# A change to a kernel

A Trainium2 kernel in raw Bass. Each change is traced through the code before it is run; then its result is given, and at the end why.

## The inputs

From the reference program:

~~~python
kernel_name = 'mk_metaformer_d1_conv_nchw256_r2_0886f8'
~~~

The reference program's inputs, by name, type and shape:

~~~text
x: float32 [16, 128, 32, 32]
L0_conv_w_qkv: float32 [768, 128]
L0_conv_w_out: float32 [128, 256]
L0_conv_b_out: float32 [128]
L0_ffn_Wr: float32 [128, 8]
L0_ffn_br: float32 [8]
L0_ffn_W1: float32 [8, 128, 128]
L0_ffn_b1: float32 [8, 128]
L0_ffn_g1: float32 [8, 128]
L0_ffn_be1: float32 [8, 128]
L0_ffn_m1: float32 [8, 128]
L0_ffn_v1: float32 [8, 128]
L0_ffn_W2: float32 [8, 128, 128]
L0_ffn_b2: float32 [8, 128]
L0_ffn_g2: float32 [8, 128]
L0_ffn_be2: float32 [8, 128]
L0_ffn_m2: float32 [8, 128]
L0_ffn_v2: float32 [8, 128]
L0_ffn_Wo: float32 [8, 128, 128]
L0_ffn_bo: float32 [8, 128]
~~~

## The kernel

This version passes the check below. Parts that the changes do not touch are left out, as marked.

~~~python
from contextlib import ExitStack
import numpy as np
import concourse.bass as bass
from concourse import mybir
F32 = mybir.dt.float32
F32R = mybir.dt.float32r
ALU = mybir.AluOpType
ACT = mybir.ActivationFunctionType
AX = mybir.AxisListType
IMAGES, C, SIDE = 16, 128, 32
PIXELS = SIDE * SIDE
CHUNKS = PIXELS // 128
HEADS, HEAD_DIM = 8, 32
LATENT = HEADS * HEAD_DIM
EXPERTS, HIDDEN = 8, 128
BANK = 512
LN_C_EPS, LN_T_EPS, BN_EPS = 1e-6, 1e-5, 1e-3
G1, V1, B1, M1, BE1, G2, V2, B2, M2, BE2 = range(10)
S1, T1, S2 = range(3)
MINUS_HALF, BN_EPS_K, ONE_C, MINUS_ONE = range(4)
CONSTANTS = {MINUS_HALF: -0.5, BN_EPS_K: BN_EPS, ONE_C: 1.0 / C, MINUS_ONE: -1.0}
TWO_MEAN, DIFFERENCE, SQUARES, BETWEEN, MINUS_MEAN, WITHIN, VARIANCE, RSTD, SHIFT = range(9)
def wait(engine, semaphore, count):
    if not isinstance(count, int) or count > 0:
        engine.wait_ge(semaphore, count)
def at(t, n):
    return isinstance(t, int) and t == n
def metaformer_kernel(nc, x, w_qkv, w_out, b_out, Wr, br, W1, W2, Wo, small, bo, ident_in, heads_in, out):
    SLOTS = IMAGES * EXPERTS
    L3_LAG = 4
    RING = 4
    SPREAD = 2
    BRIDGED = 4
    x1_dram = nc.dram_tensor("x1_scratch", [IMAGES, C, PIXELS], F32, kind="Internal").ap()
    xn2_dram = nc.dram_tensor("xn2_scratch", [IMAGES, C, PIXELS], F32, kind="Internal").ap()
    route_dram = nc.dram_tensor("route_scratch", [EXPERTS, PIXELS], F32, kind="Internal").ap()
    with ExitStack() as ctx:
        def sb(name, shape, dt=F32):
            return ctx.enter_context(nc.sbuf_tensor(name, shape, dt))
        def sem(name):
            return ctx.enter_context(nc.semaphore(name))
        psum = ctx.enter_context(nc.psum_tensor("psum", [128, 8, BANK], F32))
        def banks(first, n):
            return psum[:, first:first + n, :].rearrange("p b n -> p (b n)")
        w_hi = sb("w_hi", [128, 3, EXPERTS, 128], F32R)
# ... lines 46 to 56 left out
        def as_tokens(n):
            return route_all[:, n].rearrange("p (n c) -> p n c", n=CHUNKS)
# ... lines 59 to 90 left out
        mT_hi = sb("mT_hi", [C, C], F32R)
        mT_lo = sb("mT_lo", [C, C], F32R)
        xn2T = sb("xn2T", [128, CHUNKS, C])
        xn2 = [sb(f"xn2_{p}", [C, PIXELS]) for p in range(2)]
        st = [sb(f"st{k}", [128, CHUNKS, 6]) for k in range(2)]
        ln = [sb(f"ln{k}", [128, 9, CHUNKS]) for k in range(2)]
        p_tok, p_chan, p_k, p_e, p_g = banks(0, 2), banks(2, 2), banks(4, 2), banks(6, 1), banks(7, 1)
# ... lines 98 to 101 left out
        in_loaded = [sem(f"in_loaded{p}") for p in range(2)]
        res_loaded = [sem(f"res_loaded{p}") for p in range(2)]
        x1_stored = [sem(f"x1_stored{p}") for p in range(2)]
        xn2_stored = [sem(f"xn2_stored{p}") for p in range(2)]
        const_set = sem("const_set")
        wT_done, wk_hi_done, wT_moved = sem("wT_done"), sem("wk_hi_done"), sem("wT_moved")
        bn_step, cols_done, bcast_done, scaled = sem("bn_step"), sem("cols_done"), sem("bcast_done"), sem("scaled")
        shift_done, w1_shifted, w_hi_done, w_split = sem("shift_done"), sem("w1_shifted"), sem("w_hi_done"), sem("w_split")
        k_done, ctx_done, tx_done, y_done = sem("k_done"), sem("ctx_done"), sem("tx_done"), sem("y_done")
        m_done, mx_done, e_done, g_done = sem("m_done"), sem("mx_done"), sem("e_done"), sem("g_done")
        xnt_done, x1t_done, xn2t_done = sem("xnt_done"), sem("x1t_done"), sem("xn2t_done")
        xn2_moved, exp_done, m_hi_done = sem("xn2_moved"), sem("exp_done"), sem("m_hi_done")
        e_moved, xn_hi_done = sem("e_moved"), sem("xn_hi_done")
        copy1_done, copy2_done = sem("copy1_done"), sem("copy2_done")
        g_moved, max_done, negmax_done, ctx_moved = sem("g_moved"), sem("max_done"), sem("negmax_done"), sem("ctx_moved")
        rsum_done, y_moved, stats1_done, m_lo_done = sem("rsum_done"), sem("y_moved"), sem("stats1_done"), sem("m_lo_done")
        x1_done, xn_lo_done, stats2_done, norm2_first = sem("x1_done"), sem("xn_lo_done"), sem("stats2_done"), sem("norm2_first")
# ... lines 119 to 124 left out
        ln_done = [sem(f"ln_done{k}") for k in range(2)]
        norm1_done, norm2_last, feat_done = sem("norm1_done"), sem("norm2_last"), sem("feat_done")
        def rounds(engine, step):
            def valid(t):
                return dict(s=t + 2 < IMAGES, a=0 <= t + 1 < IMAGES, b=0 <= t < IMAGES, c=0 <= t - 1 < IMAGES,
                            f=0 <= t - 2 < IMAGES, d=0 <= t - 3 < IMAGES)
            for t in range(-2, 5):
                step(t, t % 2, **valid(t))
            with engine.Fori(0, (IMAGES - 8) // 2) as i:
                for t in (5, 6):
                    step(2 * i + t, t % 2, s=True, a=True, b=True, c=True, f=True, d=True)
            for t in range(IMAGES - 3, IMAGES):
                step(t, t % 2, **valid(t))
        def x1_tokens(image):
            return xT if at(image, IMAGES - 1) else x1T
        def norm1_split(image):
            return 5 if at(image, 0) else 0
        def norm2_split(image):
            return 5 if isinstance(image, int) and image >= IMAGES - 3 else 3
        def last_round(step, t):
            step(t, t % 2, s=False, a=False, b=False, c=t == IMAGES, f=t <= IMAGES + 1, d=True)
# ... lines 146 to 155 left out
        xs_in = [sb(f"xs_in{p}", [C, PIXELS]) for p in range(2)]
# ... lines 157 to 166 left out
        xs_loaded = [sem(f"xs_loaded{p}") for p in range(2)]
# ... lines 168 to 171 left out
        turned, feat_moved, logits_done, step_done = sem("turned"), sem("feat_moved"), sem("logits_done"), sem("step_done")
# ... lines 173 to 181 left out
        def slots(engine, slot):
            period = 2 * EXPERTS
            first = L3_LAG + EXPERTS
            for s in range(BRIDGED, first):
                slot(s, s, s // EXPERTS)
            trips = (SLOTS - first) // period
            with engine.Fori(0, trips) as i:
                for k in range(first, first + period):
                    slot(period * i + k, k % period, 2 * i + k // EXPERTS)
            for s in range(first + trips * period, SLOTS + L3_LAG):
                slot(s, s % period, s // EXPERTS)
        def exists(s):
            return not isinstance(s, int) or 0 <= s < SLOTS
        block = ctx.enter_context(nc.Block())
        @block.sync
        def _(sp):
# ... lines 198 to 207 left out
            sp.dma_start(br_sb[:], br).then_inc(expert_w, 16)
            for k, w in enumerate((W1, W2, Wo)):
                sp.dma_start(w_raw[:, k], w.rearrange("e c h -> c e h")).then_inc(expert_w, 16)
            def step(t, p, s, a, b, c, f, d):
                q = 1 - p
                if not isinstance(t, int) or -1 <= t < IMAGES - 3:
                    sp.wait_ge(tx_done, t + 2)
                    sp.dma_start(x_in[q], x[t + 3]).then_inc(in_loaded[q], 16)
                if at(t, IMAGES - 2):
                    for r in range(2):
                        sp.wait_ge(xn2_stored[r], 16)
                        sp.dma_start(xs_in[r][:], xn2_dram[r]).then_inc(xs_loaded[r], 16)
                if b:
                    if not isinstance(t, int) or t >= 2:
                        sp.wait_ge(x1t_done, t - 1)
                        sp.wait_ge(x1_stored[p], 8 * t - 8 * p)
                    sp.dma_start(x_res[p][:], x[t]).then_inc(res_loaded[p], 16)
                if d:
                    sp.wait_ge(xn2_moved, t - 2)
                    sp.dma_start(xn2_dram[t - 3], xn2[q][:]).then_inc(xn2_stored[q], 16)
                if c:
                    sp.wait_ge(x1_done, t)
                    sp.dma_start(x1_dram[t - 1], x_res[q][:]).then_inc(x1_stored[q], 16)
            rounds(sp, step)
            for t in range(IMAGES, IMAGES + 3):
# ... lines 233 to 236 left out
            for e in range(SPREAD, EXPERTS):
                sp.dma_start(route_all[:, e, :], route_dram[e:e + 1, :].to_broadcast([128, PIXELS])).then_inc(route_loaded[e], 16)
            for p in range(2):
                sp.wait_ge(x1_stored[p], 16 * (IMAGES // 2))
                sp.wait_ge(xn2_stored[p], 16 * (IMAGES // 2))
                sp.wait_ge(x1t_done, IMAGES)
                sp.dma_start(x_res[p][:], x1_dram[p]).then_inc(x1_loaded[p], 16)
            def load(b, p):
                sp.wait_ge(xs_lo_done, b - 1)
                sp.wait_ge(xs_hi_done, b - 1)
                sp.dma_start(xs_in[p][:], xn2_dram[b]).then_inc(xs_loaded[p], 16)
                sp.wait_ge(out_done, b - 1)
                sp.dma_start(out[b - 2], x_res[p][:]).then_inc(out_stored[p], 16)
                sp.wait_ge(out_stored[p], 8 * b - 8 * p)
                sp.dma_start(x_res[p][:], x1_dram[b]).then_inc(x1_loaded[p], 16)
            with sp.Fori(0, IMAGES // 2 - 1) as i:
                for p in range(2):
# ... lines 254 to 264 left out
        def _(pe):
            pe.wait_ge(ident_loaded, 16)
            def step(t, p, s, a, b, c, f, d):
# ... lines 268 to 282 left out
                    else:
                        pe.wait_ge(copy2_done, t - 2)
                    turn(p_tok, lambda n: x_res[p][:, 128 * n:128 * (n + 1)]).then_inc(x1t_done, 1)
                if d:
                    pe.wait_ge(norm2_first, t - 2)
                    pe.wait_ge(norm2_last, t - 2)
                    wait(pe, xn2_moved, t - 3)
                    turn(p_chan, lambda n: xn2T[:, n, :]).then_inc(xn2t_done, 1)
                if c:
                    pe.wait_ge(ctx_moved, t)
# ... lines 293 to 297 left out
                if at(t, IMAGES):
                    pe.wait_ge(exp_done, 2 * IMAGES)
                    layer1(0, 0, 0)
                if c:
# ... lines 302 to 323 left out
                    mm.then_inc(wT_done, 1)
                if c:
                    pe.wait_ge(m_lo_done, t)
                    wait(pe, xn2_moved, t - 2)
                    for n in range(2):
                        px = slice(BANK * n, BANK * (n + 1))
                        pe.matmul(p_chan[:, px], mT_hi[:], xn_hi[q][:, px], start=True, stop=False)
# ... lines 331 to 353 left out
            def spread_scales(dst, col):
                for e in range(EXPERTS):
                    mm = pe.transpose(dst[:, 128 * e:128 * (e + 1)], cols[:, col, e:e + 1].to_broadcast([128, 128]), ident[:])
                mm.then_inc(bcast_done, 1)
            def shift_weights():
                pe.wait_ge(scaled, 2)
                for e in range(EXPERTS):
                    pe.matmul(p_late[:, 128 * e:128 * (e + 1)], minus_mean[:], w_raw[:, 0, e, :], start=True, stop=False)
                    mm = pe.matmul(p_late[:, 128 * e:128 * (e + 1)], cols[:, T1, e:e + 1].to_broadcast([128, 128]), ident[:],
                                   start=False, stop=True)
                mm.then_inc(shift_done, 1)
            def shifts_through_wo():
                pe.wait_ge(t2_ready, 1)
                for e in range(EXPERTS):
                    mm = pe.matmul(p_g[0:EXPERTS, 256:384], t2_diag[:].rearrange("p e f -> p (e f)")[:, 8 * e:8 * (e + 1)],
                                   w_raw[:, 2, e, :], start=e == 0, stop=e == EXPERTS - 1)
                mm.then_inc(wo_t2_done, 1)
            def turn(dst, chunk):
                return turn_part(dst, 128, chunk)
            def turn_part(dst, rows, chunk):
                for n in range(CHUNKS):
                    mm = pe.transpose(dst[0:rows, 128 * n:128 * (n + 1)], chunk(n), ident[:])
                return mm
            def k_half(t, p, j):
                half = slice(128 * j, 128 * (j + 1))
                if j == 0:
                    pe.wait_ge(xn_lo_done, t + 1)
                wait(pe, exp_done, 2 * t + j)
                for n in range(2):
                    px = slice(BANK * n, BANK * (n + 1))
                    for w, xs in ((wkT_hi, xn_hi), (wkT_lo, xn_hi), (wkT_hi, xn_lo)):
                        mm = pe.matmul(p_k[:, px], w[:, half], xs[p][:, px],
                                       start=w is wkT_hi and xs is xn_hi, stop=xs is xn_lo)
                    mm.then_inc(k_done, 1)
            def turn_e(t, j, h):
                if h == 0:
                    pe.wait_ge(exp_done, 2 * t + j + 1)
                if isinstance(t, int) and t == j == h == 0:
                    pe.wait_ge(w1_shifted, 1)
                wait(pe, e_moved, 4 * t + 2 * j + h)
                for n in range(4):
                    chunk = 4 * h + n
                    mm = pe.transpose(p_e[:, 128 * n:128 * (n + 1)], ek[j][:, 128 * chunk:128 * (chunk + 1)], ident[:])
                mm.then_inc(e_done, 1)
            def add_g(t, p, j, h):
                pe.wait_ge(e_moved, 4 * t + 2 * j + h + 1)
                if isinstance(t, int) and t == j == h == 0:
                    pe.wait_ge(bo_full_done, 1)
                for n in range(4):
                    chunk = 4 * h + n
                    mm = pe.matmul(p_g[:, 128 * j:128 * (j + 1)], xnT[p][:, chunk, :], ekT[j][:, chunk, :],
                                   start=chunk == 0, stop=chunk == CHUNKS - 1)
                if (j, h) == (1, 1):
                    mm.then_inc(g_done, 1)
            def layer(dst, which, e, hi, lo, first, last):
                for w, part in ((w_hi, hi), (w_lo, hi), (w_hi, lo)):
                    for n in range(2):
                        px = slice(BANK * n, BANK * (n + 1))
                        mm = pe.matmul(dst[:, px], w[:, which, e, :], part[:, px],
                                       start=first and w is w_hi and part is hi, stop=last and part is lo, skip_group_check=True)
                return mm
            def layer1(s, k, image):
                e, p = k % EXPERTS, k // EXPERTS
                if e == 0:
                    pe.wait_ge(xs_lo_done, image + 1)
                wait(pe, h1_lo_done, s - 1)
                layer(z1[k % 2], 0, e, xs_hi[p], xs_lo[p], True, True).then_inc(l1_done, 1)
            def layer2(s, k):
                pe.wait_ge(h1_lo_done, s + 1)
                if isinstance(s, int) and s <= 2:
                    wait(pe, z2_moved, s)
                else:
                    pe.wait_ge(h2w_done, s)
                layer(z2, 1, k % EXPERTS, h1_hi[k % 2], h1_lo[k % 2], True, True).then_inc(l2_done, 1)
# ... lines 428 to 448 left out
            layer2(0, 0)
            layer1(2, 2, 0)
            pe.wait_ge(feat_done, IMAGES - 1)
            pe.wait_ge(xn2_moved, IMAGES - 1)
            turn(p_chan, lambda n: feat[:, n, :]).then_inc(turned, 1)
            pe.wait_ge(feat_most_moved, 1)
            last_round(step, IMAGES + 2)
            layer2(1, 1)
            pe.wait_ge(h1_lo_done, 3)
            pe.wait_ge(feat_moved, 1)
            for n in range(CHUNKS):
                mm = pe.matmul(z1[0][:, EXPERTS * n:EXPERTS * (n + 1)], featT[:, 128 * n:128 * (n + 1)], wr_sb[:], start=True, stop=True)
            mm.then_inc(logits_done, 1)
            layer1(3, 3, 0)
            pe.wait_ge(xn2_moved, IMAGES)
            pe.wait_ge(route_done, 1)
            turn_part(y, EXPERTS, lambda n: route[:, n, :]).then_inc(routeT_done, 1)
            turn(z1[0], lambda n: route[:, n, 0:1].to_broadcast([128, 128])).then_inc(spread, 1)
            layer2(2, 2)
            pe.wait_ge(routeT_moved, 1)
            turn(y, lambda n: route[:, n, 1:2].to_broadcast([128, 128])).then_inc(spread, 1)
            pe.wait_ge(spread_moved[1], 1)
            for n in range(2):
                mm = pe.matmul(y[:, BANK * n:BANK * (n + 1)], bo_full[:], routeT[:, BANK * n:BANK * (n + 1)], start=True, stop=True)
            mm.then_inc(bias_done, 1)
            pe.wait_ge(spread_moved[0], 1)
            def slot(s, k, image):
                if exists(s):
                    layer1(s, k, image)
                if exists(s - 1):
                    layer2(s - 1, k - 1)
                if exists(s - L3_LAG):
                    layer3(s, k, image)
            slots(pe, slot)
        @block.scalar
        def _(act):
            def expert_weights_high(k):
                nc.scalar.copy(w_hi[:, k].rearrange("p e h -> p (e h)"),
                               w_raw[:, k].rearrange("p e h -> p (e h)")).then_inc(w_hi_done, 1)
            def step(t, p, s, a, b, c, f, d):
                q = 1 - p
                if at(t, -1):
                    act.wait_ge(expert_w, 6 * 16)
                    expert_weights_high(2)
                if at(t, 0):
                    act.wait_ge(scaled, 2)
                    expert_weights_high(1)
                if c:
                    act.wait_ge(g_done, t)
                    wait(act, ctx_done, t - 1)
                    nc.scalar.copy(gT[:], p_g[:, 0:LATENT]).then_inc(g_moved, 1)
                if b:
                    exp_half(t, p, 0)
                if at(t, 0):
                    act.wait_ge(w1_shifted, 1)
                    expert_weights_high(0)
                if f:
                    act.wait_ge(x1t_done, t - 1)
                    if x1_tokens(t - 2) is x1T:
                        wait(act, norm2_first, t - 2)
                        wait(act, norm2_last, t - 2)
                    else:
                        act.wait_ge(norm1_done, IMAGES)
                    nc.scalar.copy(x1_tokens(t - 2)[:], p_tok).then_inc(copy2_done, 1)
                if d:
                    act.wait_ge(xn2t_done, t - 2)
                    if not isinstance(t, int) or t >= 5:
                        act.wait_ge(xn2_stored[q], 8 * t - 24 - 8 * q)
                    nc.scalar.activation(xn2[q][:], p_chan, ACT.Copy, bias=1.0).then_inc(xn2_moved, 1)
                if c:
                    act.wait_ge(m_done, t)
                    wait(act, mx_done, t - 1)
                    nc.scalar.copy(mT_hi[:], p_g[:, 256:384]).then_inc(m_hi_done, 1)
                if b:
                    move_e(t, 0, 0)
                    exp_half(t, p, 1)
                if s:
                    act.wait_ge(tx_done, t + 3)
                    wait(act, norm1_done, t + 2)
                    if at(t, -1):
                        act.wait_ge(norm1_first, 1)
                    nc.scalar.copy(xT[:], p_tok).then_inc(copy1_done, 1)
                if at(t, -2):
                    act.wait_ge(wT_done, 1)
                    nc.scalar.copy(wkT_hi[:], p_chan[:, 0:LATENT]).then_inc(wk_hi_done, 1)
                if at(t, IMAGES - 1):
                    act.wait_ge(xs_loaded[0], 16)
                    nc.scalar.copy(xs_hi[0][:], xs_in[0][:]).then_inc(xs_hi_done, 1)
                if b:
                    move_e(t, 0, 1)
                    move_e(t, 1, 0)
                if a:
                    act.wait_ge(xnt_done, t + 2)
                    wait(act, mx_done, t)
                    nc.scalar.copy(xn_hi[q][:], p_chan).then_inc(xn_hi_done, 1)
                if b:
                    move_e(t, 1, 1)
            def move_e(t, j, h):
                act.wait_ge(e_done, 4 * t + 2 * j + h + 1)
                wait(act, g_done, t)
                nc.scalar.copy(ekT[j][:, 4 * h:4 * h + 4, :].rearrange("p n d -> p (n d)"), p_e).then_inc(e_moved, 1)
            def exp_half(t, p, j):
                act.wait_ge(negmax_done, 2 * t + j + 1)
                wait(act, e_done, 4 * t + 2 * j - 2)
                if j == 0:
                    wait(act, rsum_done, t - 1)
                nc.scalar.activation(ek[j], p_k, ACT.Exp, bias=negmax[:, j:j + 1],
                                     accum_out=sums[p][:, j:j + 1]).then_inc(exp_done, 1)
            def h1_high(s, k):
                r = k % 2
                act.wait_ge(l1_done, s + 1)
                wait(act, l2_done, s - 1)
                nc.scalar.activation(h1_hi[r][:], z1[r], ACT.Relu).then_inc(h1_hi_done, 1)
            def z2_out(s):
                act.wait_ge(l2_done, s + 1)
                nc.scalar.copy(z2_early[s][:], z2).then_inc(z2_moved, 1)
            def h2_high(s, k):
                r = k % RING
                act.wait_ge(h2w_done, s + 1)
                wait(act, l3_done, s - RING + 1)
                nc.scalar.copy(h2_hi[r][:], h2w[r]).then_inc(h2_hi_done, 1)
# ... lines 570 to 575 left out
            act.wait_ge(turned, 1)
            nc.scalar.mul(feat_most[:], p_chan, 1.0 / IMAGES).then_inc(feat_most_moved, 1)
            h1_high(2, 2)
            act.wait_ge(feat_moved, 1)
            last_round(step, IMAGES + 2)
            z2_out(1)
            act.wait_ge(step_done, 3)
# ... lines 583 to 594 left out
            def slot(s, k, image):
                if exists(s):
                    h1_high(s, k)
                if exists(s - 2):
                    h2_high(s - 2, k - 2)
                if k % EXPERTS == 4 and exists(s + EXPERTS):
                    p = 1 - k // EXPERTS
                    act.wait_ge(xs_loaded[p], 8 * image + (16 if p else 24))
                    wait(act, l1_done, s - 4)
                    nc.scalar.copy(xs_hi[p][:], xs_in[p][:]).then_inc(xs_hi_done, 1)
            slots(act, slot)
        @block.vector
        def _(dve):
            flat = [w_raw[:, k].rearrange("p e h -> p (e h)") for k in range(3)]
            def low_part(k, count):
                dve.wait_ge(w_hi_done, count)
                nc.vector.tensor_tensor(w_lo[:, k].rearrange("p e h -> p (e h)"), flat[k],
                                        w_hi[:, k].rearrange("p e h -> p (e h)").bitcast(F32), ALU.subtract).then_inc(w_split, 1)
            def step(t, p, s, a, b, c, f, d):
                q = 1 - p
                if at(t, -1):
                    dve.wait_ge(ln_done[0], 1)
                    for n in range(norm1_split(0)):
                        ins = nc.vector.tensor_scalar(xnT[0][:, n, :], xT[:, n, :], ln[0][:, RSTD, n:n + 1],
# ... lines 619 to 621 left out
                    for k, scales in enumerate((p_k, p_late)):
                        dve.wait_ge(bcast_done, k + 1)
                        nc.vector.tensor_tensor(flat[k], flat[k], scales, ALU.mult).then_inc(scaled, 1)
                if d:
                    dve.wait_ge(ln_done[1], t - 2)
                    wait(dve, xn2t_done, t - 3)
                    wait(dve, feat_done, t - 3)
                    for n in range(norm2_split(t - 3)):
                        ins = nc.vector.tensor_scalar(xn2T[:, n, :], x1_tokens(t - 3)[:, n, :], ln[1][:, RSTD, n:n + 1],
                                                      ln[1][:, SHIFT, n:n + 1], ALU.mult, ALU.add)
                    ins.then_inc(norm2_first, 1)
                if at(t, IMAGES + 1):
                    h1_low(0, 0)
                if b:
                    head_max(t, 0)
                if at(t, 0):
# ... lines 638 to 640 left out
                    dve.wait_ge(scaled, 1)
                    nc.vector.tensor_tensor(flat[0], flat[0], p_late, ALU.add).then_inc(w1_shifted, 1)
                if c:
                    dve.wait_ge(ctx_done, t)
# ... lines 645 to 670 left out
                if c:
                    dve.wait_ge(mx_done, t)
                    dve.wait_ge(res_loaded[q], 8 * t + (0 if q else 8))
                    nc.vector.scalar_tensor_tensor(out=x_res[q][:], in0=p_chan, scalar=bout_sb[:, 0:1], in1=x_res[q][:],
                                                   op0=ALU.add, op1=ALU.add).then_inc(x1_done, 1)
                if f and b:
                    statistics(1, t - 2, LN_T_EPS)
                if s and b:
                    halves(0, xT, t + 2)
                if a:
                    dve.wait_ge(xn_hi_done, t + 2)
                    nc.vector.tensor_tensor(xn_lo[q][:], p_chan, xn_hi[q][:].bitcast(F32), ALU.subtract).then_inc(xn_lo_done, 1)
                if s and not b:
                    halves(0, xT, t + 2)
                if s:
                    statistics(0, t + 2, LN_C_EPS)
                if at(t, 0):
                    low_part(0, 3)
                if at(t, -2):
                    dve.wait_ge(wk_hi_done, 1)
                    nc.vector.tensor_tensor(wkT_lo[:], p_chan[:, 0:LATENT], wkT_hi[:].bitcast(F32), ALU.subtract)
                    nc.vector.tensor_copy(wvT[:], p_chan[:, LATENT:2 * LATENT])
                    nc.vector.tensor_copy(woutT[:].rearrange("p j c -> p (j c)"), p_chan[:, BANK:BANK + LATENT]).then_inc(wT_moved, 1)
            def halves(k, tokens, image):
                dve.wait_ge((copy1_done, copy2_done)[k], image + 1)
                for n in range(CHUNKS):
                    ins = nc.vector.bn_stats(st[k][:, n, :], tokens[:, n, :])
                ins.then_inc(stats_done[k], 1)
            def statistics(k, image, eps):
                h, o = st[k], ln[k]
                dve.wait_ge(stats_done[k], image + 1)
                wait(dve, ln_done[k], image)
                nc.vector.tensor_tensor(o[:, TWO_MEAN], h[:, :, 1], h[:, :, 4], ALU.add)
                nc.vector.tensor_tensor(o[:, DIFFERENCE], h[:, :, 1], h[:, :, 4], ALU.subtract)
                nc.vector.tensor_tensor(o[:, SQUARES], h[:, :, 2], h[:, :, 5], ALU.add).then_inc(sums_done[k], 1)
                dve.wait_ge(sums_done[k], image + 1)
                nc.vector.scalar_tensor_tensor(out=o[:, BETWEEN], in0=o[:, DIFFERENCE], scalar=0.25, in1=o[:, DIFFERENCE],
                                               op0=ALU.mult, op1=ALU.mult)
                nc.vector.tensor_scalar(o[:, MINUS_MEAN], o[:, TWO_MEAN], -0.5, None, ALU.mult)
                nc.vector.tensor_scalar(o[:, WITHIN], o[:, SQUARES], 1.0 / C, eps, ALU.mult, ALU.add).then_inc(terms_done[k], 1)
                dve.wait_ge(terms_done[k], image + 1)
                nc.vector.tensor_tensor(o[:, VARIANCE], o[:, WITHIN], o[:, BETWEEN], ALU.add).then_inc(var_done[k], 1)
            def head_max(t, j):
                for n in range(2):
                    dve.wait_ge(k_done, 4 * t + 2 * j + n + 1)
                    nc.vector.tensor_reduce(rawmax[:, j, n:n + 1], p_k[:, BANK * n:BANK * (n + 1)], AX.X, ALU.max).then_inc(max_done, 1)
                dve.wait_ge(max_done, 4 * t + 2 * j + 2)
                wait(dve, exp_done, 2 * t + j - 1)
                nc.vector.tensor_scalar(negmax[:, j:j + 1], rawmax[:, j, 0:1], rawmax[:, j, 1:2], -1.0,
                                        ALU.max, ALU.mult).then_inc(negmax_done, 1)
            def h1_low(s, k):
                r = k % 2
                dve.wait_ge(h1_hi_done, s + 1)
                nc.vector.scalar_tensor_tensor(out=h1_lo[r][:], in0=z1[r], scalar=0.0, in1=h1_hi[r][:].bitcast(F32),
                                               op0=ALU.max, op1=ALU.subtract).then_inc(h1_lo_done, 1)
            def weigh(s, k):
                e = k % EXPERTS
                z = z2
                if isinstance(s, int) and s < 2:
                    dve.wait_ge(z2_moved, s + 1)
                    z = z2_early[s][:]
                else:
                    dve.wait_ge(l2_done, s + 1)
                if isinstance(s, int) and s < EXPERTS:
                    dve.wait_ge(*((spread_moved[s], 1) if s < SPREAD else (route_loaded[s], 16)))
                wait(dve, h2_hi_done, s - RING + 1)
                wait(dve, h2_lo_done, s - RING + 1)
                nc.vector.scalar_tensor_tensor(out=h2w[k % RING], in0=z, scalar=minus_t2[:, e:e + 1], in1=route_all[:, e, :],
                                               op0=ALU.max, op1=ALU.mult).then_inc(h2w_done, 1)
            def finish(b, p):
                dve.wait_ge(l3_done, EXPERTS * (b + 1))
                dve.wait_ge(x1_biased, b + 1)
                nc.vector.tensor_tensor(x_res[p][:], y, x_res[p][:], ALU.add).then_inc(out_done, 1)
            rounds(dve, step)
            last_round(step, IMAGES)
            last_round(step, IMAGES + 1)
            h1_low(1, 1)
            last_round(step, IMAGES + 2)
            h1_low(2, 2)
            dve.wait_ge(xn2t_done, IMAGES)
            dve.wait_ge(feat_most_moved, 1)
            nc.vector.scalar_tensor_tensor(out=featT, in0=p_chan, scalar=1.0 / IMAGES, in1=feat_most[:],
                                           op0=ALU.mult, op1=ALU.add).then_inc(feat_moved, 1)
            dve.wait_ge(logits_done, 1)
            nc.vector.tensor_tensor(logits[:], z1[0][:, 0:CHUNKS * EXPERTS].rearrange("p (n e) -> p n e", e=EXPERTS),
                                    br_sb[:].unsqueeze(1).to_broadcast([128, CHUNKS, EXPERTS]), ALU.add).then_inc(step_done, 1)
            dve.wait_ge(step_done, 1)
            nc.vector.tensor_reduce(top[:], logits[:], AX.X, ALU.max).then_inc(step_done, 1)
# ... lines 759 to 761 left out
            dve.wait_ge(grown_done, 1)
            nc.vector.tensor_reduce(total[:], grown[:], AX.X, ALU.add).then_inc(step_done, 1)
            dve.wait_ge(step_done, 4)
            nc.vector.reciprocal(share[:], total[:]).then_inc(step_done, 1)
            dve.wait_ge(step_done, 5)
            nc.vector.tensor_tensor(route[:], grown[:], share[:].unsqueeze(2).to_broadcast([128, CHUNKS, EXPERTS]),
                                    ALU.mult).then_inc(route_done, 1)
            h1_low(3, 3)
            weigh(0, 0)
            weigh(1, 1)
            weigh(2, 2)
            def slot(s, k, image):
                if k % EXPERTS == L3_LAG and exists(s - EXPERTS):
                    finish(image - 1, 1 - k // EXPERTS)
                if exists(s):
                    h1_low(s, k)
                if exists(s - 1):
                    weigh(s - 1, k - 1)
            slots(dve, slot)
            dve.wait_ge(x1_biased, IMAGES)
            for n in range(2):
                dve.wait_ge(l3_done, SLOTS + n)
                px = slice(BANK * n, BANK * (n + 1))
                nc.vector.tensor_tensor(x_res[1][:, px], y[:, px], x_res[1][:, px], ALU.add).then_inc(last_done, 1)
        @block.gpsimd
        def _(pool):
# ... lines 788 to 790 left out
            for k, value in CONSTANTS.items():
                nc.gpsimd.memset(const[:, k], value).then_inc(const_set, 1)
            pool.wait_ge(const_set, 3 + len(CONSTANTS))
            steps = [0]
            def bn(ins):
                steps[0] += 1
                ins.then_inc(bn_step, 1)
                pool.wait_ge(bn_step, steps[0])
            pool.wait_ge(small_loaded, 16)
            for k, (g, v, b, m, be, s) in enumerate(((G1, V1, B1, M1, BE1, S1), (G2, V2, B2, M2, BE2, S2))):
# ... lines 801 to 808 left out
                else:
                    nc.gpsimd.tensor_tensor(t2[:], bn_tmp[:, k], small_sb[:, be], ALU.add).then_inc(cols_done, 1)
            pool.wait_ge(cols_done, 1)
            nc.gpsimd.tensor_tensor(minus_t2[:], t2[:], const[:, MINUS_ONE], ALU.mult)
            nc.gpsimd.tensor_copy(t2_diag[:, :, 0], t2[:]).then_inc(t2_ready, 1)
            def statistics(k, image):
                o = ln[k]
                pool.wait_ge(var_done[k], image + 1)
                nc.gpsimd.tensor_tensor(o[:, RSTD], o[:, VARIANCE], const[:, MINUS_HALF], ALU.pow).then_inc(rstd_done[k], 1)
                pool.wait_ge(rstd_done[k], image + 1)
                nc.gpsimd.tensor_tensor(o[:, SHIFT], o[:, MINUS_MEAN], o[:, RSTD], ALU.mult).then_inc(ln_done[k], 1)
            def norm(k, dst, src, chunks, done):
                nc.gpsimd.tensor_tensor(ln_wait[:], const[:, ONE_C], const[:, ONE_C], ALU.add)
                for n in chunks:
                    ins = nc.gpsimd.tensor_scalar(dst[:, n, :], src[:, n, :], ln[k][:, RSTD, n:n + 1], ln[k][:, SHIFT, n:n + 1],
                                                  ALU.mult, ALU.add)
                ins.then_inc(done, 1)
            def split_low(b, p):
                pool.wait_ge(xs_hi_done, b + 1)
                nc.gpsimd.tensor_tensor(xs_lo[p][:], xs_in[p][:], xs_hi[p][:].bitcast(F32), ALU.subtract).then_inc(xs_lo_done, 1)
            def h2_low(s, k):
                r = k % RING
                pool.wait_ge(h2_hi_done, s + 1)
                nc.gpsimd.tensor_tensor(h2_lo[r][:], h2w[r], h2_hi[r][:].bitcast(F32), ALU.subtract).then_inc(h2_lo_done, 1)
            def step(t, p, s, a, b, c, f, d):
                q = 1 - p
                if a:
                    pool.wait_ge(ln_done[0], t + 2)
                    wait(pool, g_done, t)
                    norm(0, xnT[q], xT, range(norm1_split(t + 1), CHUNKS), norm1_done)
                if d and (not isinstance(t, int) or t < IMAGES + 2):
                    pool.wait_ge(norm2_first, t - 2)
                    pool.wait_ge(norm2_last, t - 2)
                    wait(pool, feat_done, t - 3)
                    nc.gpsimd.tensor_tensor(feat[:], feat[:], xn2T[:], ALU.add).then_inc(feat_done, 1)
                if at(t, IMAGES - 1):
                    split_low(0, 0)
                if f:
                    statistics(1, t - 2)
                    pool.wait_ge(ln_done[1], t - 1)
                    wait(pool, xn2t_done, t - 2)
                    wait(pool, feat_done, t - 2)
                    norm(1, xn2T, x1_tokens(t - 2), range(norm2_split(t - 2), CHUNKS), norm2_last)
                if s:
                    wait(pool, norm1_done, t + 2)
                    statistics(0, t + 2)
            rounds(pool, step)
            def bias_x1(b, p):
                pool.wait_ge(x1_loaded[p], 8 * b + (8 if p else 16))
                nc.gpsimd.tensor_tensor(x_res[p][:], x_res[p][:], bias_out, ALU.add).then_inc(x1_biased, 1)
            for t in range(IMAGES, IMAGES + 3):
                last_round(step, t)
            h2_low(0, 0)
            h2_low(1, 1)
            pool.wait_ge(bias_moved, 1)
            bias_x1(0, 0)
            def slot(s, k, image):
                if exists(s - 2):
                    h2_low(s - 2, k - 2)
                if k % EXPERTS == 5 and exists(s + EXPERTS):
                    split_low(image + 1, 1 - k // EXPERTS)
                if k % EXPERTS == 1 and exists(s):
                    bias_x1(image, k // EXPERTS)
            slots(pool, slot)
def kernel(x, L0_conv_w_qkv, L0_conv_w_out, L0_conv_b_out, L0_ffn_Wr, L0_ffn_br, L0_ffn_W1, L0_ffn_b1, L0_ffn_g1,
# ... lines 874 to 897 left out
    args = [nc.dram_tensor(name, a.shape, F32, kind="ExternalInput").ap() for name, a in arrays.items()]
    out = nc.dram_tensor("out_0", [IMAGES, C, PIXELS], F32, kind="ExternalOutput").ap()
# ... lines 900 to 903 left out
~~~

## The check

Each version is built for the chip and then run in the instruction-level simulator with its race detector on. The run must end, and the outputs must be finite and agree with the reference within bounds. A version can fail by a data race, a semaphore race, a deadlock, NaN or inf, wrong values, a read of memory that it has not written, or a refusal by the build. The simulator fills memory that was never written with NaN and refuses most reads of bytes that still belong to an earlier tile. The race detector takes semaphore waits and drains, with what follows from them, as order. Queue order serves between TensorE's matmuls and transposes, except in the row-tile case below; on another engine it does not order a compute instruction's write after an earlier compute instruction's read, whatever the distance. It also counts as data races, when nothing orders them, two engines on one PSUM bank and 32-partition quadrant, reads included; two matmuls from different row tiles of one tiling mode into one bank and quadrant; and two Pool instructions in which different Q7 cores both read or both write the same 16 partitions, the cores being counted from each operand's start partition. A wait on an engine's compute instruction covers its earlier compute instructions. Most reads of SBUF or PSUM bytes last written under another tensor's name are refused, padding included.

## Change 1, to the kernel above

~~~diff
--- before.py
+++ after.py
@@ -32,7 +32,7 @@
     SPREAD = 2
     BRIDGED = 4
     x1_dram = nc.dram_tensor("x1_scratch", [IMAGES, C, PIXELS], F32, kind="Internal").ap()
-    xn2_dram = nc.dram_tensor("xn2_scratch", [IMAGES, C, PIXELS], F32, kind="Internal").ap()
+    rows_dram = nc.dram_tensor("rows_scratch", [IMAGES, 2, PIXELS], F32, kind="Internal").ap()
     route_dram = nc.dram_tensor("route_scratch", [EXPERTS, PIXELS], F32, kind="Internal").ap()
     with ExitStack() as ctx:
         def sb(name, shape, dt=F32):
@@ -91,7 +91,7 @@
         mT_hi = sb("mT_hi", [C, C], F32R)
         mT_lo = sb("mT_lo", [C, C], F32R)
         xn2T = sb("xn2T", [128, CHUNKS, C])
-        xn2 = [sb(f"xn2_{p}", [C, PIXELS]) for p in range(2)]
+        rows = [sb(f"row_{name}", [C, PIXELS]) for name in ("rstd", "shift")]
         st = [sb(f"st{k}", [128, CHUNKS, 6]) for k in range(2)]
         ln = [sb(f"ln{k}", [128, 9, CHUNKS]) for k in range(2)]
         p_tok, p_chan, p_k, p_e, p_g = banks(0, 2), banks(2, 2), banks(4, 2), banks(6, 1), banks(7, 1)
@@ -102,7 +102,8 @@
         in_loaded = [sem(f"in_loaded{p}") for p in range(2)]
         res_loaded = [sem(f"res_loaded{p}") for p in range(2)]
         x1_stored = [sem(f"x1_stored{p}") for p in range(2)]
-        xn2_stored = [sem(f"xn2_stored{p}") for p in range(2)]
+        rows_stored, rows_loaded = sem("rows_stored"), sem("rows_loaded")
+        xs_scaled, xs_made = sem("xs_scaled"), sem("xs_made")
         const_set = sem("const_set")
         wT_done, wk_hi_done, wT_moved = sem("wT_done"), sem("wk_hi_done"), sem("wT_moved")
         bn_step, cols_done, bcast_done, scaled = sem("bn_step"), sem("cols_done"), sem("bcast_done"), sem("scaled")
@@ -110,7 +111,7 @@
         k_done, ctx_done, tx_done, y_done = sem("k_done"), sem("ctx_done"), sem("tx_done"), sem("y_done")
         m_done, mx_done, e_done, g_done = sem("m_done"), sem("mx_done"), sem("e_done"), sem("g_done")
         xnt_done, x1t_done, xn2t_done = sem("xnt_done"), sem("x1t_done"), sem("xn2t_done")
-        xn2_moved, exp_done, m_hi_done = sem("xn2_moved"), sem("exp_done"), sem("m_hi_done")
+        exp_done, m_hi_done = sem("exp_done"), sem("m_hi_done")
         e_moved, xn_hi_done = sem("e_moved"), sem("xn_hi_done")
         copy1_done, copy2_done = sem("copy1_done"), sem("copy2_done")
         g_moved, max_done, negmax_done, ctx_moved = sem("g_moved"), sem("max_done"), sem("negmax_done"), sem("ctx_moved")
@@ -184,7 +185,7 @@
             first = L3_LAG + EXPERTS
             for s in range(BRIDGED, first):
                 slot(s, s, s // EXPERTS)
-            trips = (SLOTS - first) // period
+            trips = (SLOTS - first) // period - 1
             with engine.Fori(0, trips) as i:
                 for k in range(first, first + period):
                     slot(period * i + k, k % period, 2 * i + k // EXPERTS)
@@ -208,23 +209,33 @@
             sp.dma_start(br_sb[:], br).then_inc(expert_w, 16)
             for k, w in enumerate((W1, W2, Wo)):
                 sp.dma_start(w_raw[:, k], w.rearrange("e c h -> c e h")).then_inc(expert_w, 16)
+            def load_rows(b):
+                for k in range(2):
+                    sp.dma_start(rows[k][:], rows_dram[b, k:k + 1, :].to_broadcast([128, PIXELS])).then_inc(rows_loaded, 16)
             def step(t, p, s, a, b, c, f, d):
                 q = 1 - p
+                if d:
+                    sp.wait_ge(ln_done[1], t - 2)
+                    sp.dma_start(rows_dram[t - 3].rearrange("s (n p) -> p s n", p=128),
+                                 ln[1][:, RSTD:SHIFT + 1, :],
+                                 allow_slow_non_contiguous=True).then_inc(rows_stored, 16)
                 if not isinstance(t, int) or -1 <= t < IMAGES - 3:
                     sp.wait_ge(tx_done, t + 2)
                     sp.dma_start(x_in[q], x[t + 3]).then_inc(in_loaded[q], 16)
-                if at(t, IMAGES - 2):
+                if at(t, IMAGES - 3):
+                    sp.wait_ge(rows_stored, 32)
+                    load_rows(0)
                     for r in range(2):
-                        sp.wait_ge(xn2_stored[r], 16)
-                        sp.dma_start(xs_in[r][:], xn2_dram[r]).then_inc(xs_loaded[r], 16)
+                        sp.wait_ge(x1_stored[r], 16)
+                        sp.dma_start(xs_in[r][:], x1_dram[r]).then_inc(xs_loaded[r], 16)
+                if at(t, IMAGES - 1):
+                    sp.wait_ge(xs_made, 1)
+                    load_rows(1)
                 if b:
                     if not isinstance(t, int) or t >= 2:
                         sp.wait_ge(x1t_done, t - 1)
                         sp.wait_ge(x1_stored[p], 8 * t - 8 * p)
                     sp.dma_start(x_res[p][:], x[t]).then_inc(res_loaded[p], 16)
-                if d:
-                    sp.wait_ge(xn2_moved, t - 2)
-                    sp.dma_start(xn2_dram[t - 3], xn2[q][:]).then_inc(xn2_stored[q], 16)
                 if c:
                     sp.wait_ge(x1_done, t)
                     sp.dma_start(x1_dram[t - 1], x_res[q][:]).then_inc(x1_stored[q], 16)
@@ -238,13 +249,15 @@
                 sp.dma_start(route_all[:, e, :], route_dram[e:e + 1, :].to_broadcast([128, PIXELS])).then_inc(route_loaded[e], 16)
             for p in range(2):
                 sp.wait_ge(x1_stored[p], 16 * (IMAGES // 2))
-                sp.wait_ge(xn2_stored[p], 16 * (IMAGES // 2))
+                sp.wait_ge(rows_stored, 16 * IMAGES)
                 sp.wait_ge(x1t_done, IMAGES)
                 sp.dma_start(x_res[p][:], x1_dram[p]).then_inc(x1_loaded[p], 16)
             def load(b, p):
+                sp.wait_ge(xs_made, b)
+                load_rows(b)
                 sp.wait_ge(xs_lo_done, b - 1)
                 sp.wait_ge(xs_hi_done, b - 1)
-                sp.dma_start(xs_in[p][:], xn2_dram[b]).then_inc(xs_loaded[p], 16)
+                sp.dma_start(xs_in[p][:], x1_dram[b]).then_inc(xs_loaded[p], 16)
                 sp.wait_ge(out_done, b - 1)
                 sp.dma_start(out[b - 2], x_res[p][:]).then_inc(out_stored[p], 16)
                 sp.wait_ge(out_stored[p], 8 * b - 8 * p)
@@ -283,10 +296,9 @@
                     else:
                         pe.wait_ge(copy2_done, t - 2)
                     turn(p_tok, lambda n: x_res[p][:, 128 * n:128 * (n + 1)]).then_inc(x1t_done, 1)
-                if d:
-                    pe.wait_ge(norm2_first, t - 2)
-                    pe.wait_ge(norm2_last, t - 2)
-                    wait(pe, xn2_moved, t - 3)
+                if at(t, IMAGES + 2):
+                    pe.wait_ge(norm2_first, IMAGES)
+                    pe.wait_ge(norm2_last, IMAGES)
                     turn(p_chan, lambda n: xn2T[:, n, :]).then_inc(xn2t_done, 1)
                 if c:
                     pe.wait_ge(ctx_moved, t)
@@ -324,7 +336,6 @@
                     mm.then_inc(wT_done, 1)
                 if c:
                     pe.wait_ge(m_lo_done, t)
-                    wait(pe, xn2_moved, t - 2)
                     for n in range(2):
                         px = slice(BANK * n, BANK * (n + 1))
                         pe.matmul(p_chan[:, px], mT_hi[:], xn_hi[q][:, px], start=True, stop=False)
@@ -449,7 +460,6 @@
             layer2(0, 0)
             layer1(2, 2, 0)
             pe.wait_ge(feat_done, IMAGES - 1)
-            pe.wait_ge(xn2_moved, IMAGES - 1)
             turn(p_chan, lambda n: feat[:, n, :]).then_inc(turned, 1)
             pe.wait_ge(feat_most_moved, 1)
             last_round(step, IMAGES + 2)
@@ -460,7 +470,6 @@
                 mm = pe.matmul(z1[0][:, EXPERTS * n:EXPERTS * (n + 1)], featT[:, 128 * n:128 * (n + 1)], wr_sb[:], start=True, stop=True)
             mm.then_inc(logits_done, 1)
             layer1(3, 3, 0)
-            pe.wait_ge(xn2_moved, IMAGES)
             pe.wait_ge(route_done, 1)
             turn_part(y, EXPERTS, lambda n: route[:, n, :]).then_inc(routeT_done, 1)
             turn(z1[0], lambda n: route[:, n, 0:1].to_broadcast([128, 128])).then_inc(spread, 1)
@@ -510,11 +519,6 @@
                     else:
                         act.wait_ge(norm1_done, IMAGES)
                     nc.scalar.copy(x1_tokens(t - 2)[:], p_tok).then_inc(copy2_done, 1)
-                if d:
-                    act.wait_ge(xn2t_done, t - 2)
-                    if not isinstance(t, int) or t >= 5:
-                        act.wait_ge(xn2_stored[q], 8 * t - 24 - 8 * q)
-                    nc.scalar.activation(xn2[q][:], p_chan, ACT.Copy, bias=1.0).then_inc(xn2_moved, 1)
                 if c:
                     act.wait_ge(m_done, t)
                     wait(act, mx_done, t - 1)
@@ -532,7 +536,7 @@
                     act.wait_ge(wT_done, 1)
                     nc.scalar.copy(wkT_hi[:], p_chan[:, 0:LATENT]).then_inc(wk_hi_done, 1)
                 if at(t, IMAGES - 1):
-                    act.wait_ge(xs_loaded[0], 16)
+                    act.wait_ge(xs_made, 1)
                     nc.scalar.copy(xs_hi[0][:], xs_in[0][:]).then_inc(xs_hi_done, 1)
                 if b:
                     move_e(t, 0, 1)
@@ -576,7 +580,6 @@
             act.wait_ge(turned, 1)
             nc.scalar.mul(feat_most[:], p_chan, 1.0 / IMAGES).then_inc(feat_most_moved, 1)
             h1_high(2, 2)
-            act.wait_ge(feat_moved, 1)
             last_round(step, IMAGES + 2)
             z2_out(1)
             act.wait_ge(step_done, 3)
@@ -599,7 +602,7 @@
                     h2_high(s - 2, k - 2)
                 if k % EXPERTS == 4 and exists(s + EXPERTS):
                     p = 1 - k // EXPERTS
-                    act.wait_ge(xs_loaded[p], 8 * image + (16 if p else 24))
+                    act.wait_ge(xs_made, image + 2)
                     wait(act, l1_done, s - 4)
                     nc.scalar.copy(xs_hi[p][:], xs_in[p][:]).then_inc(xs_hi_done, 1)
             slots(act, slot)
@@ -624,7 +627,6 @@
                         nc.vector.tensor_tensor(flat[k], flat[k], scales, ALU.mult).then_inc(scaled, 1)
                 if d:
                     dve.wait_ge(ln_done[1], t - 2)
-                    wait(dve, xn2t_done, t - 3)
                     wait(dve, feat_done, t - 3)
                     for n in range(norm2_split(t - 3)):
                         ins = nc.vector.tensor_scalar(xn2T[:, n, :], x1_tokens(t - 3)[:, n, :], ln[1][:, RSTD, n:n + 1],
@@ -686,6 +688,9 @@
                     statistics(0, t + 2, LN_C_EPS)
                 if at(t, 0):
                     low_part(0, 3)
+                if at(t, IMAGES - 2):
+                    scale_xs(0, 0)
+                    shift_xs(0, 0)
                 if at(t, -2):
                     dve.wait_ge(wk_hi_done, 1)
                     nc.vector.tensor_tensor(wkT_lo[:], p_chan[:, 0:LATENT], wkT_hi[:].bitcast(F32), ALU.subtract)
@@ -737,6 +742,14 @@
                 wait(dve, h2_lo_done, s - RING + 1)
                 nc.vector.scalar_tensor_tensor(out=h2w[k % RING], in0=z, scalar=minus_t2[:, e:e + 1], in1=route_all[:, e, :],
                                                op0=ALU.max, op1=ALU.mult).then_inc(h2w_done, 1)
+            def scale_xs(b, p):
+                dve.wait_ge(xs_loaded[p], 8 * b + (8 if p else 16))
+                dve.wait_ge(rows_loaded, 32 * b + 32)
+                nc.vector.tensor_tensor(xs_in[p][:], xs_in[p][:], rows[0][:], ALU.mult).then_inc(xs_scaled, 1)
+            def shift_xs(b, p):
+                dve.wait_ge(xs_scaled, b + 1)
+                nc.vector.scalar_tensor_tensor(out=xs_in[p][:], in0=xs_in[p][:], scalar=1.0, in1=rows[1][:],
+                                               op0=ALU.add, op1=ALU.add).then_inc(xs_made, 1)
             def finish(b, p):
                 dve.wait_ge(l3_done, EXPERTS * (b + 1))
                 dve.wait_ge(x1_biased, b + 1)
@@ -747,10 +760,11 @@
             h1_low(1, 1)
             last_round(step, IMAGES + 2)
             h1_low(2, 2)
-            dve.wait_ge(xn2t_done, IMAGES)
+            dve.wait_ge(xn2t_done, 1)
             dve.wait_ge(feat_most_moved, 1)
             nc.vector.scalar_tensor_tensor(out=featT, in0=p_chan, scalar=1.0 / IMAGES, in1=feat_most[:],
                                            op0=ALU.mult, op1=ALU.add).then_inc(feat_moved, 1)
+            scale_xs(1, 1)
             dve.wait_ge(logits_done, 1)
             nc.vector.tensor_tensor(logits[:], z1[0][:, 0:CHUNKS * EXPERTS].rearrange("p (n e) -> p n e", e=EXPERTS),
                                     br_sb[:].unsqueeze(1).to_broadcast([128, CHUNKS, EXPERTS]), ALU.add).then_inc(step_done, 1)
@@ -767,6 +781,7 @@
             nc.vector.tensor_tensor(route[:], grown[:], share[:].unsqueeze(2).to_broadcast([128, CHUNKS, EXPERTS]),
                                     ALU.mult).then_inc(route_done, 1)
             h1_low(3, 3)
+            shift_xs(1, 1)
             weigh(0, 0)
             weigh(1, 1)
             weigh(2, 2)
@@ -777,6 +792,10 @@
                     h1_low(s, k)
                 if exists(s - 1):
                     weigh(s - 1, k - 1)
+                if k % EXPERTS == 2 and exists(s + EXPERTS):
+                    scale_xs(image + 1, 1 - k // EXPERTS)
+                if k % EXPERTS == 3 and exists(s + EXPERTS):
+                    shift_xs(image + 1, 1 - k // EXPERTS)
             slots(dve, slot)
             dve.wait_ge(x1_biased, IMAGES)
             for n in range(2):
@@ -814,6 +833,8 @@
             def statistics(k, image):
                 o = ln[k]
                 pool.wait_ge(var_done[k], image + 1)
+                if k == 1:
+                    wait(pool, rows_stored, 16 * image)
                 nc.gpsimd.tensor_tensor(o[:, RSTD], o[:, VARIANCE], const[:, MINUS_HALF], ALU.pow).then_inc(rstd_done[k], 1)
                 pool.wait_ge(rstd_done[k], image + 1)
                 nc.gpsimd.tensor_tensor(o[:, SHIFT], o[:, MINUS_MEAN], o[:, RSTD], ALU.mult).then_inc(ln_done[k], 1)
@@ -846,7 +867,6 @@
                 if f:
                     statistics(1, t - 2)
                     pool.wait_ge(ln_done[1], t - 1)
-                    wait(pool, xn2t_done, t - 2)
                     wait(pool, feat_done, t - 2)
                     norm(1, xn2T, x1_tokens(t - 2), range(norm2_split(t - 2), CHUNKS), norm2_last)
                 if s:
~~~

### Trace

1. Hunks in order.
- `rows_dram` [16, 2, 1024] replaces `xn2_dram`.
- `rows[0..1]` [128, 1024] replace `xn2[0..1]`.
- Semaphores `rows_stored`, `rows_loaded`, `xs_scaled`, `xs_made` enter; `xn2_stored` x2 and `xn2_moved` leave.
- `slots`: `trips` is one less.
- SP: `load_rows`, a store of `ln[1][:, RSTD:SHIFT+1]`, the early `xs_in` loads at t=13 from `x1_dram`, `load_rows(1)` at t=15, new waits in the tail and in `load`.
- PE: `xn2T` is turned into `p_chan` only at t=18; three `xn2_moved` waits go.
- ACT: the `xn2` copy and its waits go, `feat_moved` goes, `xs_made` replaces `xs_loaded`.
- DVE: a `xn2t_done` wait goes; `scale_xs` and `shift_xs` enter at t=14, around the logits, and in slots; the featT wait becomes 1.
- Pool: `statistics(1)` waits on `rows_stored`; one `xn2t_done` wait goes.

2. Value. Before, xn2 was `p_chan` + 1 with xn2T = x1\*RSTD + SHIFT. Now `scale_xs` gives x1\*rstd and `shift_xs` gives (that + 1) + shift. RSTD=7 and SHIFT=8, so the slice has shape [128, 2, 8]. The destination `"s (n p) -> p s n"` puts partition p, chunk n at pixel 128n+p, which matches `turn`'s chunks 128n..128n+127. The broadcast row then multiplies each channel's pixel correctly. The values agree.

3. Store legality. The destination's last step is 128 elements, so there is one descriptor per element: 128\*2\*8 = 2048, or 128 data descriptors per engine over 16 engines. The DMA page of the Trainium skill puts the HWDGE limit at 65,535 per engine. SBUF partitions lie in dim 0. The keyword `allow_slow_non_contiguous` is builder behaviour that the printed lines do not show elsewhere.

4. Is `ln[1]` overwritten during the store? The store of image m is issued at SP step m+3 after `ln_done[1]` reaches m+1, which covers RSTD and SHIFT. Pool's `statistics(1, m+1)` waits `rows_stored` 16(m+1). At m=0, image 0 skips the wait and image 1 waits 16; at m=8 it waits 144; at m=14 it waits 240. DVE's statistics write only indices 0 to 6. The DMA bytes are disjoint from those.

5. Can that wait deadlock? Pool step t needs the store that heads SP step t. SP gets there after `x1_done` t-1 and `tx_done` t+1, both from rounds up to t-1, and `ln_done[1]` t-2 comes from Pool step t-1. Nothing points forward.

6. Semaphore race on `rows_stored`: store m+1 waits for `ln_done[1]` m+2, which follows Pool's wait for store m. One store is in flight at a time, so counts 32 and 256 have one meaning each. In the tail, image 15 is stored at t=18 if the loop over 16..18 calls `last_round`; those lines are partly left out, but the header and the other engines' rounds agree.

7. `rows_loaded`: each `load_rows` adds 32. `load_rows(1)` waits `xs_made` 1, which follows DVE's wait for 32. `load(b)` waits `xs_made` b. Thus `32 * b + 32` is met only by complete loads, and both row buffers have been read first.

8. `xs_in` loads. Image 0: `xs_loaded[0]` 16. Image 1: 8+8=16. Image 2: 16+16=32. Image 3: 24+8=32. Image 15: 120+8=128, eight loads. At t=13, `x1_stored[r]` 16 is the first store; store r+2 came only after the `8 * t - 8 * p` wait. The t=13 load now comes a round earlier: could something live in `xs_in`? It is its own tensor, and a printed earlier user is absent; aliases on left-out lines 157 to 166 cannot be checked.

9. In-place updates. `shift_xs` waits `xs_scaled` b+1, ordering the DVE read-after-write and write-after-read. ACT waits `xs_made` b+1 before `xs_hi`, and Pool's `split_low` waits `xs_hi_done`. The reload waits `xs_lo_done` b-1 and `xs_hi_done` b-1, covering image b-2. All operands are fp32 SBUF on 128 partitions from partition 0.

10. Startup waits. SP step 13 loads; DVE at the end of step 14 makes image 0; SP and ACT step 15 wait for `xs_made` 1. DVE step 14 needs only rounds up to 14. `scale_xs(1, 1)` needs `rows_loaded` 64, issued at SP step 15. `shift_xs(1, 1)` precedes `weigh(2)`, whose `route_loaded[2]` is issued by SP before its `load` loop. No cycle forms.

11. Slots. `trips` = 116//16 - 1 = 6, so the loop covers s=12..107 and the static tail 108..131. At s=10, image 1, p = 1-10//8 = 0: `scale_xs(2, 0)`. At s=11: `shift_xs(2, 0)`, `xs_made` 3. ACT at s=12 waits image+2 = 3. Last loop trip, i=5: k=26 gives image 13, so image 14 is made, k%16=10, p=0. Tail: s=114 scales image 15; s=122 has `exists(130)` false. The old seventh trip would have had k=26 with image 15 and scaled image 16, so the shortened count is needed and adequate. Static s in the tail passes `weigh` and `layer2` unchanged; `layer3` is left out.

12. Steady-state deadlock? `scale_xs(b)` at slot 8(b-1)+2 needs `load(b)`, and so the out store in `load(b-1)`, which waits `out_done` b-2, the finish of image b-3 at slot 8(b-2)+4. For b=3: slot 18 against slot 12. `xs_made` b needed by `load(b)` is at slot 8(b-2)+3, also earlier. `xs_lo_done` b-1 comes at slot 8(b-2)+5. The order holds at each image.

13. `p_chan` after the removed waits. The mx matmul at step t overwrites what `xn_lo` and `xn_hi` read. It waits `m_lo_done` t on DVE, which follows the `xn_lo` of step t-1, which waited `xn_hi_done`. ACT no longer reads `p_chan` there. Closed.

14. `turn(p_chan, feat)` without `xn2_moved`: the last reader is DVE's x1 of image 15, step 16. `feat_done` 15 needs `norm2_first` 15, a DVE instruction of step 17, later in its queue. It covers that read. The turn at t=18 follows `feat_most_moved`; DVE reads `p_chan` after `xn2t_done` 1, which only that turn increments. The route turns follow PE's `feat_moved` wait, which covers a possible `y` on those banks.

15. `xn2T` overwrites: DVE waits `feat_done` t-3 and Pool's own wait is t-2, so the addition of the previous image has read it. PE reads it only for image 15, after which no norm writes. ACT's lost `feat_moved` leaves `z2_out(1)` behind `l2_done` 2, with `layer2(1, 1)` issued after the t=18 turn; `z2_early` is on a left-out line. Later ACT work waits `step_done` 3.

16. Space: `rows` is byte for byte the size of `xn2`; semaphores grow by one net.

17. Weighing: no printed line leaves an access unordered or a count unreachable. The riskiest new access is the DMA read of RSTD and SHIFT beside Pool's next statistics, closed by `wait(pool, rows_stored, 16 * image)`. Left over are the keyword and aliases on unseen lines. The forecast is a pass.

Verdict before the run: it passes the check (chance of passing: 82 in 100).

### Result

The version passed the check. It also gave the right result on a Trainium2 chip.

## Why change 1 passed

A near version deadlocked:

~~~text
DeadlockException: Deadlock detected!
simulate(): machine quiescent with 11 timeline(s) still parked — deadlock:
  The program has branches, so an instruction said to be still to come may never run.
  Core 0: DVE is stuck at I-4721 (FusedRegOps, just before kernel.py:748): xs_loaded0 (Sem169) is 128 and must be >= 144. Everything found on this core that adds to it has run; SP I-262 (DMACopy, kernel.py:260) is the last in program order.
  Core 0: PL is stuck at I-4649 (TensorTensor, kernel.py:853): h2_hi_done (Sem208) is 122 and must be >= 123. ACT I-2935 (TensorCopy, kernel.py:573) would add 1, but comes 1 instruction after I-2934, where ACT is stuck; 5 more instructions would add to it.
[cut]
~~~

From that version to this one:

~~~diff
--- before.py
+++ after.py
@@ -186,5 +186,5 @@
             for s in range(BRIDGED, first):
                 slot(s, s, s // EXPERTS)
-            trips = (SLOTS - first) // period
+            trips = (SLOTS - first) // period - 1
             with engine.Fori(0, trips) as i:
                 for k in range(first, first + period):
~~~

The easiest place to break was the end of the slot loop. Inside `Fori`, `s` is not a Python int, so `exists(s)` is always true and `exists(s + EXPERTS)` filters nothing. The added DVE lines run at `k % EXPERTS == 2` and `== 3`.

With the near version's `(SLOTS - first) // period` = 116 // 16 = 7 trips, the loop covers s = 12 to 123. On the last trip (i = 6), k = 26 is s = 122 and image 15, so `scale_xs(16, 0)` runs. It waits `8 * b + (8 if p else 16)` = 144 on `xs_loaded[0]`. Only images 0, 2 to 14 load there: 8 × 16 = 128. The message prints exactly 128 against 144 for DVE. Having weighed up to slot 121, DVE leaves `h2w_done` at 122; ACT likely waits for 123, and Pool is stuck for `h2_hi_done` 123.

With `- 1`, six trips cover s = 12 to 107. The static tail 108 to 131 has int `s`: s = 114 scales image 15, s = 115 shifts it, and at s = 122 `exists(130)` is false. The rule comes from the code: a guard that works only on ints needs its cutoff in unrolled slots. The kernel before the change ran seven trips safely because its look-ahead stopped in the loop at k = 20 and 21 (s = 116 and 117), which prepare image 15.

The trace in hindsight. The forecast was right. Step 11 decided it, down to the seventh trip that "scaled image 16".

Step 1 is false in "three `xn2_moved` waits go": four leave the PE code, with counts t - 3, t - 2, IMAGES - 1 and IMAGES. Step 12 is false in "`xs_lo_done` b-1 comes at slot 8(b-2)+5": that count is `split_low` of image b-2, at slot 8(b-3)+5, for b = 3 slot 5; its conclusion stands.

The pass settles the doubts about `allow_slow_non_contiguous` in step 3 and aliases of `xs_in` in step 8. Steps 6, 8, 11 and 15 touched left-out lines; step 14 guessed at a "possible `y`" on those banks.

To carry over. When look-ahead work guarded by an int-only test is added to a partly rolled loop, compute the last rolled trip's image and compare its wait with the total increments available, and check that the cutoff falls in the unrolled tail.
